# A change to a kernel

A Trainium2 kernel in raw Bass. Each change is traced through the code before it is run; then its result is given, and at the end why.

## The inputs

From the reference program:

~~~python
kernel_name = 'mk_flamingo_gated_d1_seqx_r8_0289f3'
~~~

The reference program's inputs, by name, type and shape:

~~~text
x: float32 [32, 64, 512]
ctx_4096: float32 [32, 64, 512]
fside_Bx32xSxS2_0: float32 [32, 32, 64, 64]
mask_BxSxS2_bk0: bool [32, 64, 64]
g_xattn: float32 [1]
g_ffn: float32 [1]
L0_xattn_Wq: float32 [512, 4096]
L0_xattn_Wk: float32 [512, 4096]
L0_xattn_Wv: float32 [512, 4096]
L0_xattn_Wo: float32 [4096, 512]
L0_ffn_weight: float32 [512, 512]
L0_ffn_bias: float32 [512]
L0_ffn_lora_A: float32 [3, 16, 512]
L0_ffn_lora_B: float32 [3, 512, 16]
L0_ffn_lora_start_indices: int32 [4]
~~~

## The kernel

This version passes the check below. Parts that the changes do not touch are left out, as marked.

~~~python
from contextlib import ExitStack
import numpy as np
import concourse.bass as bass
from concourse import mybir
F32 = mybir.dt.float32
F32R = mybir.dt.float32r
I32 = mybir.dt.int32
U8 = mybir.dt.uint8
ALU = mybir.AluOpType
ACT = mybir.ActivationFunctionType
X = mybir.AxisListType.X
P = 128
NB = 32
S = 64
D = 512
H = 32
DH = 128
NL = 3
R = 16
C = D // P
BLK = 512
BLOCKS = NB * S // BLK
PB = BLK // P
BATCHES = BLK // S
G = 4
GROUPS = BLOCKS * H // G
SLOTS = BLOCKS * H
LAST = SLOTS - 1
OT_BUFS = 5
BIAS_ROW = S
PAIR = 2 * P
SCALE = float(DH) ** -0.5
EPS = 1e-5
MASKED = -1e30
LEAD, FFN = 0, 1
FFN_SUMS, FFN_PIECES, FFN_TURNS, LORA, DENSE = (5, 6), (7, 8, 11, 12), (9, 10, 13, 14), (15, 16), (17, 18, 19, 20)
X_LOAD, LEAD_SUMS, LEAD_PIECES, LEAD_TURNS = 21, (22, 25), (23, 24, 27, 28), (25, 26, 29, 30)
LORA_PIECES = (5, 6)
def turn_at(n):
    b, s = divmod(n, H)
    if n < SLOTS and b > 0 and s in FFN_TURNS:
        return FFN, b - 1, FFN_TURNS.index(s)
    if n < SLOTS and b < BLOCKS - 1 and s in LEAD_TURNS:
        return LEAD, b + 1, LEAD_TURNS.index(s)
    return None
def sums_at(n):
    b, s = divmod(n, H)
    if n < SLOTS and b > 0 and s in FFN_SUMS:
        return FFN, b - 1, FFN_SUMS.index(s)
    if n < SLOTS and b < BLOCKS - 1 and s in LEAD_SUMS:
        return LEAD, b + 1, LEAD_SUMS.index(s)
    return None
def lora_at(n):
    b, s = divmod(n, H)
    return (b - 1, LORA.index(s)) if n < SLOTS and b > 0 and s in LORA else None
def dense_at(n):
    b, s = divmod(n, H)
    return (b - 1, DENSE.index(s)) if n < SLOTS and b > 0 and s in DENSE else None
def piece_at(n):
    b, s = divmod(n, H)
    if n < SLOTS and b == 0 and s in LORA_PIECES:
        return 2 + LORA_PIECES.index(s), "lora", LORA_PIECES.index(s)
    if n < SLOTS and b > 0 and s in FFN_PIECES:
        return 8 * b + FFN_PIECES.index(s), "dense", FFN_PIECES.index(s)
    if n < SLOTS and b < BLOCKS - 1 and s in LEAD_PIECES:
        return 8 * b + 4 + LEAD_PIECES.index(s), "context", LEAD_PIECES.index(s)
    return None
PIECES = 28
def run(norm, b):
    if norm == LEAD:
        return max(2 * b - 1, 0)
    return 2 * b + 2 if b < BLOCKS - 1 else 2 * BLOCKS - 1
def values_at(n):
    if n % G == G - 1 and n < LAST:
        return n // G + 1, (0, 1)
    if n % G == 0 and 0 < n < SLOTS:
        return n // G, (2, 3)
    return None
def output_at(n):
    if n % G in (1, 2) and n > G and n < SLOTS:
        return n // G - 1, (0, 1) if n % G == 1 else (2, 3)
    return None
# ... lines 83 to 95 left out
FIRST_JOBS = [("v", 0, t) for t in range(PB)] + [("turn", LEAD, 0, t) for t in range(PB)]
LAST_JOBS = ([("o", GROUPS - 1, t) for t in range(PB)] + [("turn", FFN, BLOCKS - 1, t) for t in range(PB)]
             + [("lora", BLOCKS - 1, p) for p in range(2)] + [("dense", BLOCKS - 1, t) for t in range(PB)])
ALL_JOBS = FIRST_JOBS + [j for n in range(SLOTS) for j in jobs_in(n)] + LAST_JOBS
NUMBER = {j: i for i, j in enumerate(ALL_JOBS)}
ROUNDED = {}
for _j in ALL_JOBS:
    if _j[0] in ("v", "turn"):
        ROUNDED[_j] = len(ROUNDED) + 1
def raw_count(n):
    return n if n <= LAST - 3 else n - 2
def flamingo_block(nc, x, ctxt, pair_bias, mask, wq, wk, wv, wo, g_xattn, g_ffn, wf, fbias, lora_a, lora_b,
                   lora_starts, lora_const, out):
    with ExitStack() as ctx:
        def sb(name, shape, dt=F32):
            return ctx.enter_context(nc.sbuf_tensor(name, shape, dt))
        def two(name, shape):
            return [sb(f"{name}_{p}", shape, F32R) for p in ("hi", "lo")]
        def pb(name):
            return ctx.enter_context(nc.psum_tensor(name, [P, 512], F32))
        def sem(name):
            return ctx.enter_context(nc.semaphore(name))
        xt = [two(f"xt{i}", [P, C, BLK]) for i in range(2)]
        ct = [two(f"ct{i}", [P, C, BLK]) for i in range(2)]
        acc = [sb(f"acc{i}", [P, PB, D]) for i in range(2)]
        raw_q, raw_k = sb("raw_q", [P, C, DH]), sb("raw_k", [P, C, DH])
        raw_vo = [sb(f"raw_vo{i}", [P, 512]) for i in range(2)]
        q_w, k_w = two("wq", [P, C, DH]), two("wk", [P, C, DH])
        v_w, o_w = two("wv", [P, C, G * DH]), two("wo", [P, G, D])
        qt = two("qt", [P, BLK])
        kt = sb("kt", [P, PB, 2, P], F32R)
        v = two("v", [P, 3, PB, G * DH // 2])
        ot = [two(f"ot{i}", [P, BLK]) for i in range(OT_BUFS)]
        pt = sb("pt", [P, PB, 2, P], F32R)
        raw_bias = [sb(f"raw_bias{i}", [P, 2, PB, S]) for i in range(2)]
        score = sb("score", [P, PB, S])
        attn = sb("attn", [P, BLK])
        prob = sb("prob", [P, PB, S])
# ... lines 134 to 140 left out
        row_kept = sb("row_kept", [P, BLOCKS * PB])
        a_w, b_w = two("a", [P, C, P]), two("b", [P, D])
        lora_u = sb("lora_u", [P, PAIR])
        stage = [sb(f"stage{i}", [P, 512]) for i in range(2)]
# ... lines 145 to 162 left out
        s_two = ctx.enter_context(nc.psum_tensor("s_two", [P, PB, 2, P], F32))
        pv_two = ctx.enter_context(nc.psum_tensor("pv_two", [P, PB, 2, P], F32))
        turned = pv_two[:, 0, :, :].rearrange("p a (c s) -> p (a c) s", s=S)
        raw_q_in, raw_k_in, mask_in, gate_in, g1_in, starts_in, const_in = (
            sem(f"{m}_in") for m in ("raw_q", "raw_k", "mask", "gate", "g1", "starts", "const"))
        raw_vo_in, stage_in, bias_in, lead_ct_in = (
            [sem(f"{m}_in{i}") for i in range(2)] for m in ("raw_vo", "stage", "bias", "lead_ct"))
        x_in, lead_wv_in, stored = ([sem(f"{m}{i}") for i in range(PB)] for m in ("x_in", "lead_wv_in", "stored"))
        q_ps, k_ps, s_ps, pv_ps, vo_ps = (sem(f"{m}_ps") for m in ("q", "k", "s", "pv", "vo"))
        q_hi, k_hi, vo_hi, pt_hi, ot_hi, wq_hi, wk_hi, wv_hi, wo_hi, stage_hi, lead_ct_hi, lora_hi = (
            sem(f"{m}_hi") for m in ("q", "k", "vo", "pt", "ot", "wq", "wk", "wv", "wo", "stage", "lead_ct", "lora"))
        q_lo, k_lo, pt_lo, ot_lo, wq_lo, wk_lo, wv_lo, wo_lo, stage_lo, lead_ct_lo, lora_lo = (
            sem(f"{m}_lo") for m in ("q", "k", "pt", "ot", "wq", "wk", "wv", "wo", "stage", "lead_ct", "lora"))
        vo_free, ot_b, ot_sum, acc_done = sem("vo_free"), sem("ot_b"), sem("ot_sum"), sem("acc_done")
        gate_done, exp_done, var_done, pow_done, bias_done = (
            sem(f"{m}_done") for m in ("gate", "exp", "var", "pow", "bias"))
        score_b_done, score_done, max_done, shift_done, sum_done, inv_done, rscale_done, prob_done = (
            sem(f"{m}_done") for m in ("score_b", "score", "max", "shift", "sum", "inv", "rscale", "prob"))
        stats_done, aggr_done, rstd_done, xn_done = (
            sem(f"{m}_done") for m in ("stats", "aggr", "rstd", "xn"))
        ident_done, zero_done, seg_done, mask_done, kept_done, half_done, row_done, pt_zero, square_done, turn_done = (
            sem(f"{m}_done") for m in ("ident", "zero", "seg", "mask", "kept", "half", "row", "pt_zero", "square", "turn"))
        def parts(pair, *at):
            return [p[at] for p in pair]
        def cols(i, n):
            return slice(i * n, (i + 1) * n)
        def by(bank, n):
            return bank[:, :].rearrange("p (a b) -> p a b", a=n)
        def flat(t):
            return t.rearrange("p a b -> p (a b)")
        def f32(part):
            return part.bitcast(F32)
        def v_at(part, g, t):
            return v[part][:, 0:g % 2 + 2:g % 2 + 1, t, :]
        def wait(eng, done, count):
            if count > 0:
                eng.wait_ge(done, count)
        def bank_of(job):
            return vo_bank[NUMBER[job] % 2]
        def k_part(part):
            return kt[:, :, part, :]
        def mm3(pe, to, left, right, first, last):
            pe.matmul(to, left[0], right[0], start=first, stop=False)
            pe.matmul(to, left[0], right[1], start=False, stop=False)
            return pe.matmul(to, left[1], right[0], start=False, stop=last)
        def both(pe, to, left, right):
            pe.matmul(to, left[0], right, start=True, stop=False)
            return pe.matmul(to[:, 0, :], left[1], right[:, 0], start=False, stop=True)
        block = ctx.enter_context(nc.Block())
        @block.sync
        def _(sp):
            def load(to, src, done):
                sp.dma_start(to, src).then_inc(done, 16)
            def head(m):
                wait(sp, wq_lo, m)
                load(flat(raw_q[:, :, :]), wq[m % H], raw_q_in)
                wait(sp, wk_lo, m)
                load(flat(raw_k[:, :, :]), wk[m % H], raw_k_in)
            def raw_pair(n):
                i, g = n % G, n // G
                for k in range(2):
                    if i in (1, 2) and g + 1 < GROUPS:
                        piece = 2 * (i - 1) + k
                        wait(sp, wo_lo, G * (g - 1) + 2 + k + 1 if i == 1 else 0)
                        wait(sp, wv_lo, G * (g + 1) + k + 1 if i == 2 else 0)
                        load(raw_vo[k][:, :], wv[C * ((g + 1) % (H // G)) + piece], raw_vo_in[k])
                    elif i == G - 1 and n < SLOTS:
                        wait(sp, wv_lo, min(G * (g + 1) + 2 + k + 1, G * GROUPS))
                        wait(sp, wo_lo, G * (g - 1) + 2 + k + 1)
                        load(raw_vo[k][:, :], wo[(G * g + k) % H], raw_vo_in[k])
                    elif i == 0 and n > 0:
                        sp.wait_ge(wo_lo, G * (g - 1) + k + 1)
                        load(raw_vo[k][:, :], wo[(G * (g - 1) + 2 + k) % H], raw_vo_in[k])
            def bias(m):
                wait(sp, score_b_done, 2 * m - 2)
                load(raw_bias[m % 2][:, :, :, :].rearrange("p a b c -> p (a b c)"), pair_bias[m], bias_in[m % 2])
            def piece(z):
                if z >= PIECES:
                    return
                b, s = divmod(z, 8)
                to, done = stage[z % 2], stage_in[z % 2]
                wait(sp, stage_lo, z - 1 if z >= 4 else 0)
                if z == 2:
                    sp.wait_ge(zero_done, 1)
                    sp.dma_start(by(to, C)[:, :, 0:NL * R], lora_a).then_inc(done, 16)
                elif z == 3:
                    sp.wait_ge(zero_done, 2)
                    sp.dma_start(to[0:NL * R, :], lora_b).then_inc(done, 16)
                    sp.dma_start(to[BIAS_ROW:BIAS_ROW + 1, :], fbias).then_inc(done, 16)
                elif s < 4:
                    load(to[:, :], wf[s], done)
                else:
                    load(to[:, :], ctxt[C * (b + 1) + s - 4], done)
            def store(b, t):
                sp.wait_ge(vo_free, NUMBER["dense", b, t] + 1)
                sp.dma_start(out[PB * b + t], acc[b % 2][:, t, :]).then_inc(stored[t], 16)
            for c in range(2):
                load(xn[c][:, :], ctxt[c], lead_ct_in[c])
                load(acc[0][:, c, :], x[c], x_in[c])
            for c in range(2):
                load(stage[c][:, :], ctxt[2 + c], stage_in[c])
                load(acc[0][:, 2 + c, :], x[2 + c], x_in[2 + c])
            sp.dma_start(mask_u8[:, :, :], mask).then_inc(mask_in, 16)
            bias(0)
            bias(1)
            head(1)
            raw_pair(1)
            piece(2)
            piece(3)
            for n in range(SLOTS):
                b, s = divmod(n, H)
                if n + 2 < SLOTS:
                    head(n + 2)
                if n % 2 == 0 and 2 <= n < SLOTS - 2:
                    bias(n // 2 + 1)
                if n > 0:
                    raw_pair(n + 1)
                at = piece_at(n)
                if at:
                    piece(at[0] + 2)
                if dense_at(n):
                    store(*dense_at(n))
                if s == X_LOAD and b < BLOCKS - 1:
                    if b == 0:
                        sp.wait_ge(wv_lo, C)
                    for t in range(PB):
                        wait(sp, stored[t], 16 * b)
                        load(acc[(b + 1) % 2][:, t, :], x[PB * (b + 1) + t], x_in[t])
            for t in range(PB):
                store(BLOCKS - 1, t)
            for t in range(PB):
                sp.wait_ge(stored[t], 16 * BLOCKS)
        @block.tensor
        def _(pe):
            def queries(n):
                b = n // H
                if n % H == 0:
                    pe.wait_ge(vo_free, NUMBER["turn", LEAD, b, PB - 1] + 1)
                pe.wait_ge(wq_lo, n + 1)
                wait(pe, q_lo, n)
                for c in range(C):
                    mm = mm3(pe, q_bank[:, :], parts(q_w, slice(None), c, slice(None)),
                             parts(xt[b % 2], slice(None), c, slice(None)), c == 0, c == C - 1)
                mm.then_inc(q_ps, 1)
            def keys(n):
                b = n // H
                pe.wait_ge(wk_lo, n + 1)
                wait(pe, k_lo, n)
                for c in range(C):
                    mm = mm3(pe, k_bank[:, :], parts(k_w, slice(None), c, slice(None)),
                             parts(ct[b % 2], slice(None), c, slice(None)), c == 0, c == C - 1)
                mm.then_inc(k_ps, 1)
            def context_ready(b):
                if b == 0:
                    pe.wait_ge(lead_ct_lo, 2)
                    pe.wait_ge(stage_lo, 2)
                else:
                    pe.wait_ge(stage_lo, 8 * b)
            def values(g, t):
                job, b = ("v", g, t), g // (H // G)
                if t == 0:
                    pe.wait_ge(wv_lo, C * (g + 1))
                    if g % (H // G) == 0:
                        context_ready(b)
                wait(pe, vo_free, NUMBER[job] - 1)
                for c in range(C):
                    mm = mm3(pe, bank_of(job)[:, :], parts(ct[b % 2], slice(None), c, cols(t, P)),
                             parts(v_w, slice(None), c, slice(None)), c == 0, c == C - 1)
                mm.then_inc(vo_ps, 1)
            def output(g, t):
                job = ("o", g, t)
                if t == 0:
                    pe.wait_ge(ot_lo, G * (g + 1))
                    pe.wait_ge(wo_lo, G * (g + 1))
                wait(pe, vo_free, NUMBER[job] - 1)
                for h in range(G):
                    mm = mm3(pe, bank_of(job)[:, :], parts(ot[(G * g + h) % OT_BUFS], slice(None), cols(t, P)),
                             parts(o_w, slice(None), h, slice(None)), h == 0, h == G - 1)
                mm.then_inc(vo_ps, 1)
            def main_job(n, k):
                if values_at(n):
                    g, tiles = values_at(n)
                    values(g, tiles[k])
                elif output_at(n):
                    g, tiles = output_at(n)
                    output(g, tiles[k])
            def scores(n):
                pe.wait_ge(q_lo, n + 1)
                pe.wait_ge(k_lo, n + 1)
                wait(pe, score_done, n)
                for m in range(PB):
                    mm = both(pe, s_two[:, m, :, :], parts(qt, slice(None), cols(m, P)), kt[:, m, :, :])
                mm.then_inc(s_ps, 1)
            def attention(n):
                g, h = divmod(n, G)
                pe.wait_ge(vo_free, NUMBER["v", g, PB - 1] + 1)
                pe.wait_ge(pt_lo, n + 1)
                wait(pe, ot_sum, n)
                for t in range(PB):
                    mm = both(pe, pv_two[:, t, :, :], parts(v, slice(None), h // 2 * (1 + g % 2), t, cols(h % 2, DH)), pt[:, t, :, :])
                mm.then_inc(pv_ps, 1)
            def turn(norm, b, t):
                job = ("turn", norm, b, t)
                pe.wait_ge(xn_done, PB * run(norm, b) + t + 1)
                wait(pe, vo_free, NUMBER[job] - 1)
                for c in range(C):
                    mm = pe.transpose(bank_of(job)[:, cols(c, P)], xn[t % 2][:, cols(c, P)], ident[:, :])
                mm.then_inc(vo_ps, 1)
            def lora_inner(b, p):
                job = ("lora", b, p)
                wait(pe, vo_free, max(NUMBER[job] - 1, NUMBER["turn", FFN, b, 2 * p + 1] + 1))
                if b == 0:
                    pe.wait_ge(stage_lo, 4)
                for c in range(C):
                    mm = mm3(pe, bank_of(job)[:, 0:PAIR], parts(a_w, slice(None), c, slice(None)),
                             parts(xt[b % 2], slice(None), c, cols(p, PAIR)), c == 0, c == C - 1)
                mm.then_inc(vo_ps, 1)
            def dense(b, t):
                job = ("dense", b, t)
                if t == 0:
                    pe.wait_ge(stage_lo, 8 * min(b + 1, BLOCKS - 1) + C)
                wait(pe, vo_free, NUMBER[job] - 1)
                f_w = ct[0 if b == BLOCKS - 1 else b % 2]
                for c in range(C):
                    mm3(pe, bank_of(job)[:, :], parts(xt[b % 2], slice(None), c, cols(t, P)),
                        parts(f_w, slice(None), c, slice(None)), c == 0, False)
                pe.wait_ge(lora_lo, 2 * b + t // 2 + 1)
                mm3(pe, bank_of(job)[:, :], parts(lo_t, slice(None), t // 2, cols(t % 2, P)),
                    parts(b_w, slice(None), slice(None)), False, True).then_inc(vo_ps, 1)
            def slot(n):
                if n > 0:
                    queries(n)
                    keys(n)
                    main_job(n, 0)
                    main_job(n, 1)
                if turn_at(n):
                    turn(*turn_at(n))
                if lora_at(n):
                    lora_inner(*lora_at(n))
                if dense_at(n):
                    dense(*dense_at(n))
                scores(n)
                if n > 0:
                    attention(n - 1)
# ... lines 407 to 413 left out
            for n in range(SLOTS):
                slot(n)
            attention(LAST)
            for t in range(PB):
                output(GROUPS - 1, t)
            for t in range(PB):
                turn(FFN, BLOCKS - 1, t)
            for p in range(2):
                lora_inner(BLOCKS - 1, p)
            for t in range(PB):
                dense(BLOCKS - 1, t)
        @block.scalar
        def _(act):
            def hi(to, src, done, func=ACT.Copy):
                act.activation(to, src, func).then_inc(done, 1)
            def weights_q(m):
                act.wait_ge(raw_q_in, 16 * (m + 1))
                wait(act, q_ps, m)
                hi(q_w[0][:, :, :], raw_q[:, :, :], wq_hi)
            def weights_k(m):
                act.wait_ge(raw_k_in, 16 * (m + 1))
                wait(act, k_ps, m)
                hi(k_w[0][:, :, :], raw_k[:, :, :], wk_hi)
            def weights_vo(n):
                i, g = n % G, n // G
                for k in range(2):
                    if i in (1, 2) and g + 1 < GROUPS:
                        act.wait_ge(raw_vo_in[k], 16 * raw_count(n))
                        act.wait_ge(vo_ps, NUMBER["v", g, PB - 1] + 1)
                        hi(v_w[0][:, 2 * (i - 1) + k, :], raw_vo[k][:, :], wv_hi)
                    elif i == G - 1 or (i == 0 and n > 0):
                        of = g if i == G - 1 else g - 1
                        act.wait_ge(raw_vo_in[k], 16 * raw_count(n))
                        if of > 0:
                            act.wait_ge(vo_ps, NUMBER["o", of - 1, PB - 1] + 1)
                        hi(o_w[0][:, k if i == G - 1 else 2 + k, :], raw_vo[k][:, :], wo_hi)
            def queries(n):
                wait(act, s_ps, n)
                act.wait_ge(q_ps, n + 1)
                hi(qt[0][:, :], q_bank[:, :], q_hi)
            def keys(n):
                wait(act, s_ps, n)
                act.wait_ge(k_ps, n + 1)
                hi(k_part(0), by(k_bank, PB), k_hi)
            def values(g, t):
                job = ("v", g, t)
                wait(act, pv_ps, G * (g - 1) + 2)
                act.wait_ge(vo_ps, NUMBER[job] + 1)
                hi(v_at(0, g, t), by(bank_of(job), 2), vo_hi)
            def main_job(n, k):
                if values_at(n):
                    g, tiles = values_at(n)
                    values(g, tiles[k])
            def probabilities(n):
                if n == 0:
                    act.wait_ge(pt_zero, PB)
                wait(act, pv_ps, n)
                act.wait_ge(turn_done, n + 1)
                for r in range(2):
                    rows = cols(r, S)
                    last = act.activation(pt[rows, :, 0, rows], turned[rows, :, :], ACT.Copy)
                last.then_inc(pt_hi, 1)
            def attention_half(n):
                wait(act, ot_lo, n)
                act.wait_ge(pv_ps, n + 1)
                act.activation(by(attn, PB), pv_two[:, :, 1, :], ACT.Copy).then_inc(ot_b, 1)
            def attention(n):
                if n >= OT_BUFS:
                    act.wait_ge(vo_ps, NUMBER["o", (n - OT_BUFS) // G, PB - 1] + 1)
                act.wait_ge(ot_sum, n + 1)
                hi(ot[n % OT_BUFS][0][:, :], attn[:, :], ot_hi)
            def exps(n):
                wait(act, turn_done, n)
                act.wait_ge(shift_done, n + 1)
                hi(prob[:, :, :], score[:, :, :], exp_done, ACT.Exp)
            def turn(norm, b, t):
                job = ("turn", norm, b, t)
                act.wait_ge(vo_ps, NUMBER[job] + 1)
                hi(xt[b % 2][0][:, :, cols(t, P)], by(bank_of(job), C), vo_hi)
            def piece(n):
                z, what, c = piece_at(n)
                b = n // H
                act.wait_ge(stage_in[z % 2], 16 * (z // 2 + 1 + (z % 2 if z >= 3 else 0)))
                if what == "lora":
                    to = a_w[0][:, :, :] if c == 0 else b_w[0][:, :]
                    hi(to, by(stage[0], C) if c == 0 else stage[1][:, :], stage_hi)
                elif what == "dense":
                    hi(ct[(b - 1) % 2][0][:, c, :], stage[z % 2][:, :], stage_hi)
                else:
                    if b > 0 and c == 0:
                        act.wait_ge(vo_ps, NUMBER["dense", b - 1, PB - 1] + 1)
                    hi(ct[(b + 1) % 2][0][:, c, :], stage[z % 2][:, :], stage_hi)
            def lora(b, p):
                act.wait_ge(vo_free, NUMBER["lora", b, p] + 1)
                hi(lo_t[0][:, p, :], lora_u[:, :], lora_hi)
            def slot(n):
                if n > 0:
                    queries(n)
                if n < LAST:
                    weights_q(n + 1)
                weights_vo(n)
                if n > 0:
                    keys(n)
                if n < LAST:
                    weights_k(n + 1)
                if n > 0:
                    probabilities(n - 1)
                if piece_at(n):
                    piece(n)
                if n > 0:
                    main_job(n, 0)
                    main_job(n, 1)
                if turn_at(n):
                    turn(*turn_at(n))
                if lora_at(n):
                    lora(*lora_at(n))
                if n > 0:
                    attention_half(n - 1)
                exps(n)
                if n > 0:
                    attention(n - 1)
            def load(to, src, done):
                act.dma_start(to, src).then_inc(done, 16)
            for c in range(C):
# ... lines 538 to 544 left out
            for c in range(C):
# ... lines 546 to 551 left out
                act.wait_ge(lead_wv_in[c], 16)
                hi(v_w[0][:, c, :], acc[1][:, c, :], wv_hi)
            weights_k(0)
            weights_q(0)
# ... lines 556 to 558 left out
            for t in range(PB):
                values(0, t)
            keys(0)
            for t in range(PB):
                turn(LEAD, 0, t)
            queries(0)
            for n in range(SLOTS):
                slot(n)
            probabilities(LAST)
            weights_vo(SLOTS)
            attention_half(LAST)
            attention(LAST)
            for t in range(PB):
                turn(FFN, BLOCKS - 1, t)
            for p in range(2):
                lora(BLOCKS - 1, p)
        @block.vector
        def _(dve):
            def lo(to, src, of, done):
                dve.tensor_tensor(to, src, f32(of), ALU.subtract).then_inc(done, 1)
            def queries(n):
                dve.wait_ge(q_hi, n + 1)
                lo(qt[1][:, :], q_bank[:, :], qt[0][:, :], q_lo)
            def keys(n):
                dve.wait_ge(k_hi, n + 1)
                lo(k_part(1), by(k_bank, PB), k_part(0), k_lo)
            def weights_o(n, k):
                i, g = n % G, n // G
                if i == G - 1:
                    dve.wait_ge(wo_hi, G * g + k + 1)
                    lo(o_w[1][:, k, :], raw_vo[k][:, :], o_w[0][:, k, :], wo_lo)
                elif i == 0 and n > 0:
                    dve.wait_ge(wo_hi, G * (g - 1) + 2 + k + 1)
                    lo(o_w[1][:, 2 + k, :], raw_vo[k][:, :], o_w[0][:, 2 + k, :], wo_lo)
            def values(g, t):
                job = ("v", g, t)
                dve.wait_ge(vo_hi, ROUNDED[job])
                lo(v_at(1, g, t), by(bank_of(job), 2), v_at(0, g, t), vo_free)
            def output(g, t):
                job, b = ("o", g, t), g // (H // G)
                dve.wait_ge(vo_ps, NUMBER[job] + 1)
                if g % (H // G) > 0:
                    dve.wait_ge(vo_free, NUMBER["o", g - 1, t] + 1)
                dve.tensor_tensor(acc[b % 2][:, t, :], bank_of(job)[:, :], acc[b % 2][:, t, :],
                                  ALU.add).then_inc(vo_free, 1)
            def main_job(n, k):
                if values_at(n):
                    g, tiles = values_at(n)
                    values(g, tiles[k])
                elif output_at(n):
                    g, tiles = output_at(n)
                    output(g, tiles[k])
            def transposes(n):
                dve.wait_ge(prob_done, n + 1)
                dve.transpose(turned[:, :, :], prob[:, :, :]).then_inc(square_done, 1)
                dve.wait_ge(square_done, n + 1)
                for a in range(2):
                    for i in range(2):
                        of, to = cols(2 * a + i, S // 2), cols(2 * a + 1 - i, S // 2)
                        last = dve.transpose(turned[to, :, cols(i, S // 2)], prob[of, :, cols(1 - i, S // 2)])
                last.then_inc(turn_done, 1)
            def rest_of_probabilities(n):
                dve.wait_ge(pt_hi, n + 1)
                for r in range(2):
                    rows = cols(r, S)
                    last = dve.tensor_tensor(pt[rows, :, 1, rows], turned[rows, :, :], f32(pt[rows, :, 0, rows]),
                                             ALU.subtract)
                last.then_inc(pt_lo, 1)
            def scores(n):
                m = n // 2
                dve.wait_ge(bias_done, n + 1)
                wait(dve, exp_done, n)
                dve.wait_ge(s_ps, n + 1)
                for part, plus, done in ((1, raw_bias[m % 2][:, n % 2, :, :], score_b_done),
# ... lines 633 to 641 left out
            def attention(n):
                dve.wait_ge(ot_b, n + 1)
                dve.tensor_tensor(by(attn, PB), pv_two[:, :, 0, :], by(attn, PB), ALU.add).then_inc(ot_sum, 1)
            def row_scales(n):
                dve.wait_ge(exp_done, n + 1)
                dve.tensor_reduce(row_sum[:, :], prob[:, :, :], X, ALU.add).then_inc(sum_done, 1)
                dve.wait_ge(sum_done, n + 1)
                dve.reciprocal(row_inv[:, :], row_sum[:, :]).then_inc(inv_done, 1)
            def statistics(norm, b, pair):
                r, tiles = run(norm, b), (2 * pair, 2 * pair + 1)
                for t in tiles:
                    if norm == LEAD:
                        dve.wait_ge(x_in[t], 16 * (b + 1))
                    else:
                        dve.wait_ge(vo_free, NUMBER["o", H // G * (b + 1) - 1, t] + 1)
                    dve.bn_stats(stats[:, t, :], acc[b % 2][:, t, :]).then_inc(stats_done, 1)
                dve.wait_ge(stats_done, PB * r + 2 * pair + 2)
                for t in tiles:
                    dve.bn_aggr(mean_var[:, t, :], stats[:, t, :]).then_inc(aggr_done, 1)
            def normalise(norm, b, t):
                r = run(norm, b)
                dve.wait_ge(rstd_done, 2 * r + t // 2 + 1)
                if t >= 2:
                    dve.wait_ge(vo_ps, NUMBER["turn", norm, b, t - 2] + 1)
                elif r > 0:
                    before = [job for job in ALL_JOBS if job[0] == "turn" and run(job[1], job[2]) == r - 1]
                    dve.wait_ge(vo_ps, NUMBER[before[t + 2]] + 1)
                dve.tensor_scalar(xn[t % 2][:, :], acc[b % 2][:, t, :], mean_var[:, t, 0:1], rstd[:, t:t + 1],
                                  ALU.subtract, ALU.mult).then_inc(xn_done, 1)
            def turn(norm, b, t):
                job, at = ("turn", norm, b, t), (slice(None), slice(None), cols(t, P))
                dve.wait_ge(vo_hi, ROUNDED[job])
                lo(xt[b % 2][1][at], by(bank_of(job), C), xt[b % 2][0][at], vo_free)
            def lora_gate(b, p):
                job, rows = ("lora", b, p), slice(0, S)
                dve.wait_ge(vo_ps, NUMBER[job] + 1)
                dve.wait_ge(seg_done, 2 * NL + 3)
                dve.wait_ge(row_done, 2)
                wait(dve, lora_lo, 2 * b + p)
                batches = use[rows, cols(2 * b + p, PAIR // S)]
                dve.tensor_tensor(lora_u[rows, :].rearrange("p (b s) -> p b s", s=S),
                                  bank_of(job)[rows, 0:PAIR].rearrange("p (b s) -> p b s", s=S),
                                  batches.unsqueeze(2).to_broadcast([S, PAIR // S, S]), ALU.mult).then_inc(vo_free, 1)
            def lora_rest(b, p):
                dve.wait_ge(lora_hi, 2 * b + p + 1)
                lo(lo_t[1][:, p, :], lora_u[:, :], lo_t[0][:, p, :], lora_lo)
            def dense(b, t):
                job = ("dense", b, t)
                dve.wait_ge(vo_ps, NUMBER[job] + 1)
                dve.tensor_tensor(acc[b % 2][:, t, :], bank_of(job)[:, :], acc[b % 2][:, t, :],
                                  ALU.add).then_inc(vo_free, 1)
# ... lines 693 to 714 left out
            def slot(n):
                if n > 0:
                    queries(n)
                    weights_o(n, 0)
                    transposes(n - 1)
                    keys(n)
                    rest_of_probabilities(n - 1)
                    weights_o(n, 1)
                if sums_at(n):
                    statistics(*sums_at(n))
                if turn_at(n):
                    normalise(*turn_at(n))
                if n > 0:
                    main_job(n, 0)
                    main_job(n, 1)
                if turn_at(n):
                    turn(*turn_at(n))
                if lora_at(n):
                    lora_gate(*lora_at(n))
                if dense_at(n):
                    dense(*dense_at(n))
                scores(n)
                if n > 0:
                    attention(n - 1)
                if lora_at(n):
                    lora_rest(*lora_at(n))
                row_scales(n)
# ... lines 742 to 762 left out
            queries(0)
            dve.wait_ge(mask_in, 16)
            dve.tensor_reduce(row_kept[:, :], mask_u8[:, :, :], X, ALU.max).then_inc(kept_done, 1)
            dve.wait_ge(kept_done, 1)
            constants()
            for n in range(SLOTS):
                slot(n)
            transposes(LAST)
            rest_of_probabilities(LAST)
            weights_o(SLOTS, 0)
            weights_o(SLOTS, 1)
            attention(LAST)
            for pair in range(2):
                output(GROUPS - 1, 2 * pair)
                output(GROUPS - 1, 2 * pair + 1)
                statistics(FFN, BLOCKS - 1, pair)
            normalise(FFN, BLOCKS - 1, 0)
            normalise(FFN, BLOCKS - 1, 1)
            for t in range(PB):
                turn(FFN, BLOCKS - 1, t)
# ... lines 783 to 790 left out
        def _(pool):
            def lo(to, src, of, done):
                pool.tensor_tensor(to, src, f32(of), ALU.subtract).then_inc(done, 1)
            def weights_q(m):
                pool.wait_ge(wq_hi, m + 1)
                lo(q_w[1][:, :, :], raw_q[:, :, :], q_w[0][:, :, :], wq_lo)
            def weights_k(m):
                pool.wait_ge(wk_hi, m + 1)
                lo(k_w[1][:, :, :], raw_k[:, :, :], k_w[0][:, :, :], wk_lo)
            def weights_v(n):
                i, g = n % G, n // G
                if i in (1, 2) and g + 1 < GROUPS:
                    for k in range(2):
                        c = 2 * (i - 1) + k
                        pool.wait_ge(wv_hi, C * (g + 1) + c + 1)
                        lo(v_w[1][:, c, :], raw_vo[k][:, :], v_w[0][:, c, :], wv_lo)
            def deviations(norm, b, pair):
                r, at = run(norm, b), (slice(None), cols(pair, 2))
                pool.wait_ge(half_done, 1)
                pool.wait_ge(aggr_done, PB * r + 2 * pair + 2)
                pool.tensor_scalar(var_eps[at], mean_var[:, cols(pair, 2), 1], EPS, None, ALU.add).then_inc(var_done, 1)
                pool.wait_ge(var_done, 2 * r + pair + 1)
                if norm == LEAD:
                    pool.tensor_tensor(rstd[at], var_eps[at], minus_half[at], ALU.pow).then_inc(rstd_done, 1)
                else:
                    pool.tensor_tensor(rstd[at], var_eps[at], minus_half[at], ALU.pow).then_inc(pow_done, 1)
                    pool.wait_ge(pow_done, 2 * b + pair + 1)
                    pool.tensor_scalar(rstd[at], rstd[at], gate[:, 1:2], None, ALU.mult).then_inc(rstd_done, 1)
            def masks(b):
                pool.tensor_scalar(mask_add[:, :, :], mask_u8[:, cols(b, PB), :], -1.0, -MASKED, ALU.add,
                                   ALU.mult).then_inc(mask_done, 1)
                pool.wait_ge(mask_done, b + 1)
            def add_bias(n):
                m = n // 2
                at = raw_bias[m % 2][:, n % 2, :, :]
                pool.wait_ge(bias_in[m % 2], 16 * (m // 2 + 1))
                pool.tensor_tensor(at, at, mask_add[:, :, :], ALU.add).then_inc(bias_done, 1)
            def piece(n):
                z, what, c = piece_at(n)
                b = n // H
                pool.wait_ge(stage_hi, z + 1)
                if what == "lora":
                    if c == 0:
                        lo(a_w[1][:, :, :], by(stage[0], C), a_w[0][:, :, :], stage_lo)
                    else:
                        lo(b_w[1][:, :], stage[1][:, :], b_w[0][:, :], stage_lo)
                else:
                    to = ct[(b - 1) % 2] if what == "dense" else ct[(b + 1) % 2]
                    lo(to[1][:, c, :], stage[z % 2][:, :], to[0][:, c, :], stage_lo)
            def rest_of_probabilities(n):
                pool.wait_ge(pt_hi, n + 1)
                for r in range(2):
                    rows = cols(r, S)
                    last = pool.tensor_tensor(pt[rows, :, 1, rows], turned[rows, :, :], f32(pt[rows, :, 0, rows]),
                                              ALU.subtract)
                last.then_inc(pt_lo, 1)
            def shift(n):
                pool.wait_ge(max_done, n + 1)
                pool.tensor_tensor(score[:, :, :], score[:, :, :],
                                   row_max[:, :].unsqueeze(2).to_broadcast([P, PB, S]),
                                   ALU.subtract).then_inc(shift_done, 1)
            def attention(n):
                pool.wait_ge(ot_hi, n + 1)
                lo(ot[n % OT_BUFS][1][:, :], attn[:, :], ot[n % OT_BUFS][0][:, :], ot_lo)
            def probabilities(n):
                pool.wait_ge(kept_done, 2)
                pool.wait_ge(inv_done, n + 1)
                pool.tensor_tensor(row_scale[:, :], row_inv[:, :], kept_gate[:, cols(n // H, PB)],
                                   ALU.mult).then_inc(rscale_done, 1)
                pool.wait_ge(rscale_done, n + 1)
                pool.tensor_tensor(prob[:, :, :], prob[:, :, :],
                                   row_scale[:, :].unsqueeze(2).to_broadcast([P, PB, S]), ALU.mult).then_inc(prob_done, 1)
            def slot(n):
                if n % H == 0:
                    masks(n // H)
                add_bias(n)
                if n < LAST:
                    weights_q(n + 1)
                    weights_k(n + 1)
                weights_v(n)
                if piece_at(n):
                    piece(n)
                if sums_at(n):
                    deviations(*sums_at(n))
                shift(n)
                if n > 0:
                    attention(n - 1)
                probabilities(n)
# ... lines 879 to 895 left out
_OUTS = [((NB, S, D), "float32")]
def kernel(**inputs):
# ... lines 898 to 902 left out
    def by_head(w):
        return w.reshape(C, P, H, DH).transpose(2, 1, 0, 3).reshape(H, P, C * DH)
    bias = a["fside_Bx32xSxS2_0"].reshape(BLOCKS, PB, 2, H // 2, 2, S, S)
    mask = a["mask_BxSxS2_bk0"].reshape(BLOCKS, PB, 2, S, S)
    arrays = {
# ... lines 908 to 922 left out
        "lora_const": _np.concatenate([_np.tile(_np.arange(NB, dtype=_np.float32), (P, 1)),
# ... lines 924 to 927 left out
    args = [nc.dram_tensor(k, v.shape, _mybir.dt.from_np(v.dtype), kind="ExternalInput").ap()
            for k, v in arrays.items()]
    args.append(nc.dram_tensor("out_0", (BLOCKS * PB, P, D), _mybir.dt.float32, kind="ExternalOutput").ap())
# ... lines 931 to 934 left out
~~~

## The check

Each version is built for the chip and then run in the instruction-level simulator with its race detector on. The run must end, and the outputs must be finite and agree with the reference within bounds. A version can fail by a data race, a semaphore race, a deadlock, NaN or inf, wrong values, a read of memory that it has not written, or a refusal by the build. The simulator fills memory that was never written with NaN and refuses most reads of bytes that still belong to an earlier tile.

## Change 1, to the kernel above

~~~diff
--- before.py
+++ after.py
@@ -24,6 +24,7 @@
 BATCHES = BLK // S
 G = 4
 GROUPS = BLOCKS * H // G
+FIRST_GROUPS = H // G
 SLOTS = BLOCKS * H
 LAST = SLOTS - 1
 OT_BUFS = 5
@@ -103,7 +104,7 @@
     if _j[0] in ("v", "turn"):
         ROUNDED[_j] = len(ROUNDED) + 1
 def raw_count(n):
-    return n if n <= LAST - 3 else n - 2
+    return n if n <= H - G else n - 2
 def flamingo_block(nc, x, ctxt, pair_bias, mask, wq, wk, wv, wo, g_xattn, g_ffn, wf, fbias, lora_a, lora_b,
                    lora_starts, lora_const, out):
     with ExitStack() as ctx:
@@ -120,8 +121,14 @@
         acc = [sb(f"acc{i}", [P, PB, D]) for i in range(2)]
         raw_q, raw_k = sb("raw_q", [P, C, DH]), sb("raw_k", [P, C, DH])
         raw_vo = [sb(f"raw_vo{i}", [P, 512]) for i in range(2)]
-        q_w, k_w = two("wq", [P, C, DH]), two("wk", [P, C, DH])
-        v_w, o_w = two("wv", [P, C, G * DH]), two("wo", [P, G, D])
+        q_both, k_both = (sb(f"w{m}", [P, 2, C, DH], F32R) for m in "qk")
+        v_both, o_both = sb("wv", [P, C, 2, G * DH], F32R), sb("wo", [P, G, 2, D], F32R)
+        q_w, k_w = ([both[:, p, :, :] for p in range(2)] for both in (q_both, k_both))
+        v_w, o_w = ([both[:, :, p, :] for p in range(2)] for both in (v_both, o_both))
+        wq_split, wk_split = (nc.dram_tensor(f"w{m}_split", [H, P, 2 * C * DH], F32R, kind="Internal").ap()
+                              for m in "qk")
+        wv_split, wo_split = (nc.dram_tensor(f"w{m}_split", [FIRST_GROUPS * G, P, 2 * D], F32R, kind="Internal").ap()
+                              for m in "vo")
         qt = two("qt", [P, BLK])
         kt = sb("kt", [P, PB, 2, P], F32R)
         v = two("v", [P, 3, PB, G * DH // 2])
@@ -173,6 +180,8 @@
             sem(f"{m}_hi") for m in ("q", "k", "vo", "pt", "ot", "wq", "wk", "wv", "wo", "stage", "lead_ct", "lora"))
         q_lo, k_lo, pt_lo, ot_lo, wq_lo, wk_lo, wv_lo, wo_lo, stage_lo, lead_ct_lo, lora_lo = (
             sem(f"{m}_lo") for m in ("q", "k", "pt", "ot", "wq", "wk", "wv", "wo", "stage", "lead_ct", "lora"))
+        wq_saved, wk_saved, wv_saved, wo_saved, wq_back, wk_back, wv_back, wo_back = (
+            sem(f"w{m}_{w}") for w in ("saved", "back") for m in "qkvo")
         vo_free, ot_b, ot_sum, acc_done = sem("vo_free"), sem("ot_b"), sem("ot_sum"), sem("acc_done")
         gate_done, exp_done, var_done, pow_done, bias_done = (
             sem(f"{m}_done") for m in ("gate", "exp", "var", "pow", "bias"))
@@ -213,26 +222,66 @@
         def _(sp):
             def load(to, src, done):
                 sp.dma_start(to, src).then_inc(done, 16)
+            def all_of(both):
+                return both[:, :, :, :].rearrange("p a b c -> p (a b c)")
             def head(m):
-                wait(sp, wq_lo, m)
-                load(flat(raw_q[:, :, :]), wq[m % H], raw_q_in)
-                wait(sp, wk_lo, m)
-                load(flat(raw_k[:, :, :]), wk[m % H], raw_k_in)
+                if 2 <= m <= H:
+                    sp.wait_ge(wq_lo, m)
+                    load(wq_split[m - 1], all_of(q_both), wq_saved)
+                if m < H:
+                    load(flat(raw_q[:, :, :]), wq[m], raw_q_in)
+                if 2 <= m <= H:
+                    sp.wait_ge(wk_lo, m)
+                    load(wk_split[m - 1], all_of(k_both), wk_saved)
+                if m < H:
+                    load(flat(raw_k[:, :, :]), wk[m], raw_k_in)
+            def head_back(n):
+                if n == H:
+                    sp.wait_ge(wq_saved, 16 * H)
+                    sp.wait_ge(wk_saved, 16 * H)
+                sp.wait_ge(q_ps, n)
+                load(all_of(q_both), wq_split[n % H], wq_back)
+                sp.wait_ge(k_ps, n)
+                load(all_of(k_both), wk_split[n % H], wk_back)
+            def save_pair(n):
+                i, g = n % G, n // G
+                for k in range(2):
+                    if i in (1, 2) and g + 1 < FIRST_GROUPS:
+                        c = 2 * (i - 1) + k
+                        sp.wait_ge(wv_lo, C * (g + 1) + c + 1)
+                        load(wv_split[C * (g + 1) + c], flat(v_both[:, c, :, :]), wv_saved)
+                    elif i in (G - 1, 0) and 0 < n <= H:
+                        of, h = (g, k) if i == G - 1 else (g - 1, 2 + k)
+                        sp.wait_ge(wo_lo, G * of + h + 1)
+                        load(wo_split[G * of + h], flat(o_both[:, h, :, :]), wo_saved)
+            def pair_back(n):
+                i, g = n % G, n // G
+                for k in range(2):
+                    if i in (1, 2) and FIRST_GROUPS <= g + 1 < GROUPS:
+                        c = 2 * (i - 1) + k
+                        sp.wait_ge(wv_saved, 16 * C * FIRST_GROUPS)
+                        sp.wait_ge(vo_ps, NUMBER["v", g, PB - 1] + 1)
+                        load(flat(v_both[:, c, :, :]), wv_split[C * ((g + 1) % FIRST_GROUPS) + c], wv_back)
+                    elif i in (G - 1, 0) and n > H:
+                        of, h = (g, k) if i == G - 1 else (g - 1, 2 + k)
+                        sp.wait_ge(wo_saved, 16 * G * FIRST_GROUPS)
+                        sp.wait_ge(vo_ps, NUMBER["o", of - 1, PB - 1] + 1)
+                        load(flat(o_both[:, h, :, :]), wo_split[G * (of % FIRST_GROUPS) + h], wo_back)
             def raw_pair(n):
                 i, g = n % G, n // G
                 for k in range(2):
-                    if i in (1, 2) and g + 1 < GROUPS:
+                    if i in (1, 2) and g + 1 < FIRST_GROUPS:
                         piece = 2 * (i - 1) + k
                         wait(sp, wo_lo, G * (g - 1) + 2 + k + 1 if i == 1 else 0)
                         wait(sp, wv_lo, G * (g + 1) + k + 1 if i == 2 else 0)
-                        load(raw_vo[k][:, :], wv[C * ((g + 1) % (H // G)) + piece], raw_vo_in[k])
-                    elif i == G - 1 and n < SLOTS:
-                        wait(sp, wv_lo, min(G * (g + 1) + 2 + k + 1, G * GROUPS))
+                        load(raw_vo[k][:, :], wv[C * (g + 1) + piece], raw_vo_in[k])
+                    elif i == G - 1 and n < H:
+                        wait(sp, wv_lo, min(G * (g + 1) + 2 + k + 1, G * FIRST_GROUPS))
                         wait(sp, wo_lo, G * (g - 1) + 2 + k + 1)
-                        load(raw_vo[k][:, :], wo[(G * g + k) % H], raw_vo_in[k])
-                    elif i == 0 and n > 0:
+                        load(raw_vo[k][:, :], wo[G * g + k], raw_vo_in[k])
+                    elif i == 0 and 0 < n <= H:
                         sp.wait_ge(wo_lo, G * (g - 1) + k + 1)
-                        load(raw_vo[k][:, :], wo[(G * (g - 1) + 2 + k) % H], raw_vo_in[k])
+                        load(raw_vo[k][:, :], wo[G * (g - 1) + 2 + k], raw_vo_in[k])
             def bias(m):
                 wait(sp, score_b_done, 2 * m - 2)
                 load(raw_bias[m % 2][:, :, :, :].rearrange("p a b c -> p (a b c)"), pair_bias[m], bias_in[m % 2])
@@ -269,10 +318,22 @@
             raw_pair(1)
             piece(2)
             piece(3)
+            sp.wait_ge(wq_lo, 1)
+            load(wq_split[0], all_of(q_both), wq_saved)
+            sp.wait_ge(wk_lo, 1)
+            load(wk_split[0], all_of(k_both), wk_saved)
+            sp.wait_ge(wv_lo, C)
+            for c in range(C):
+                load(wv_split[c], flat(v_both[:, c, :, :]), wv_saved)
             for n in range(SLOTS):
                 b, s = divmod(n, H)
-                if n + 2 < SLOTS:
+                if n > 0:
+                    save_pair(n - 1)
+                if n + 2 <= H:
                     head(n + 2)
+                if H <= n + 1 < SLOTS:
+                    head_back(n + 1)
+                    pair_back(n)
                 if n % 2 == 0 and 2 <= n < SLOTS - 2:
                     bias(n // 2 + 1)
                 if n > 0:
@@ -298,7 +359,10 @@
                 b = n // H
                 if n % H == 0:
                     pe.wait_ge(vo_free, NUMBER["turn", LEAD, b, PB - 1] + 1)
-                pe.wait_ge(wq_lo, n + 1)
+                if n < H:
+                    pe.wait_ge(wq_lo, n + 1)
+                else:
+                    pe.wait_ge(wq_back, 16 * (n - H + 1))
                 wait(pe, q_lo, n)
                 for c in range(C):
                     mm = mm3(pe, q_bank[:, :], parts(q_w, slice(None), c, slice(None)),
@@ -306,7 +370,10 @@
                 mm.then_inc(q_ps, 1)
             def keys(n):
                 b = n // H
-                pe.wait_ge(wk_lo, n + 1)
+                if n < H:
+                    pe.wait_ge(wk_lo, n + 1)
+                else:
+                    pe.wait_ge(wk_back, 16 * (n - H + 1))
                 wait(pe, k_lo, n)
                 for c in range(C):
                     mm = mm3(pe, k_bank[:, :], parts(k_w, slice(None), c, slice(None)),
@@ -321,7 +388,10 @@
             def values(g, t):
                 job, b = ("v", g, t), g // (H // G)
                 if t == 0:
-                    pe.wait_ge(wv_lo, C * (g + 1))
+                    if g < FIRST_GROUPS:
+                        pe.wait_ge(wv_lo, C * (g + 1))
+                    else:
+                        pe.wait_ge(wv_back, 16 * C * (g - FIRST_GROUPS + 1))
                     if g % (H // G) == 0:
                         context_ready(b)
                 wait(pe, vo_free, NUMBER[job] - 1)
@@ -333,7 +403,10 @@
                 job = ("o", g, t)
                 if t == 0:
                     pe.wait_ge(ot_lo, G * (g + 1))
-                    pe.wait_ge(wo_lo, G * (g + 1))
+                    if g < FIRST_GROUPS:
+                        pe.wait_ge(wo_lo, G * (g + 1))
+                    else:
+                        pe.wait_ge(wo_back, 16 * G * (g - FIRST_GROUPS + 1))
                 wait(pe, vo_free, NUMBER[job] - 1)
                 for h in range(G):
                     mm = mm3(pe, bank_of(job)[:, :], parts(ot[(G * g + h) % OT_BUFS], slice(None), cols(t, P)),
@@ -429,20 +502,24 @@
             def weights_q(m):
                 act.wait_ge(raw_q_in, 16 * (m + 1))
                 wait(act, q_ps, m)
+                wait(act, wq_saved, 16 * m)
                 hi(q_w[0][:, :, :], raw_q[:, :, :], wq_hi)
             def weights_k(m):
                 act.wait_ge(raw_k_in, 16 * (m + 1))
                 wait(act, k_ps, m)
+                wait(act, wk_saved, 16 * m)
                 hi(k_w[0][:, :, :], raw_k[:, :, :], wk_hi)
             def weights_vo(n):
                 i, g = n % G, n // G
                 for k in range(2):
-                    if i in (1, 2) and g + 1 < GROUPS:
+                    if i in (1, 2) and g + 1 < FIRST_GROUPS:
+                        act.wait_ge(wv_saved, 16 * C * (g + 1))
                         act.wait_ge(raw_vo_in[k], 16 * raw_count(n))
                         act.wait_ge(vo_ps, NUMBER["v", g, PB - 1] + 1)
                         hi(v_w[0][:, 2 * (i - 1) + k, :], raw_vo[k][:, :], wv_hi)
-                    elif i == G - 1 or (i == 0 and n > 0):
+                    elif i in (G - 1, 0) and 0 < n <= H:
                         of = g if i == G - 1 else g - 1
+                        wait(act, wo_saved, 16 * G * of)
                         act.wait_ge(raw_vo_in[k], 16 * raw_count(n))
                         if of > 0:
                             act.wait_ge(vo_ps, NUMBER["o", of - 1, PB - 1] + 1)
@@ -509,12 +586,12 @@
             def slot(n):
                 if n > 0:
                     queries(n)
-                if n < LAST:
+                if n + 1 < H:
                     weights_q(n + 1)
                 weights_vo(n)
                 if n > 0:
                     keys(n)
-                if n < LAST:
+                if n + 1 < H:
                     weights_k(n + 1)
                 if n > 0:
                     probabilities(n - 1)
@@ -565,7 +642,6 @@
             for n in range(SLOTS):
                 slot(n)
             probabilities(LAST)
-            weights_vo(SLOTS)
             attention_half(LAST)
             attention(LAST)
             for t in range(PB):
@@ -584,10 +660,10 @@
                 lo(k_part(1), by(k_bank, PB), k_part(0), k_lo)
             def weights_o(n, k):
                 i, g = n % G, n // G
-                if i == G - 1:
+                if i == G - 1 and n < H:
                     dve.wait_ge(wo_hi, G * g + k + 1)
                     lo(o_w[1][:, k, :], raw_vo[k][:, :], o_w[0][:, k, :], wo_lo)
-                elif i == 0 and n > 0:
+                elif i == 0 and 0 < n <= H:
                     dve.wait_ge(wo_hi, G * (g - 1) + 2 + k + 1)
                     lo(o_w[1][:, 2 + k, :], raw_vo[k][:, :], o_w[0][:, 2 + k, :], wo_lo)
             def values(g, t):
@@ -769,8 +845,6 @@
                 slot(n)
             transposes(LAST)
             rest_of_probabilities(LAST)
-            weights_o(SLOTS, 0)
-            weights_o(SLOTS, 1)
             attention(LAST)
             for pair in range(2):
                 output(GROUPS - 1, 2 * pair)
@@ -799,7 +873,7 @@
                 lo(k_w[1][:, :, :], raw_k[:, :, :], k_w[0][:, :, :], wk_lo)
             def weights_v(n):
                 i, g = n % G, n // G
-                if i in (1, 2) and g + 1 < GROUPS:
+                if i in (1, 2) and g + 1 < FIRST_GROUPS:
                     for k in range(2):
                         c = 2 * (i - 1) + k
                         pool.wait_ge(wv_hi, C * (g + 1) + c + 1)
@@ -864,7 +938,7 @@
                 if n % H == 0:
                     masks(n // H)
                 add_bias(n)
-                if n < LAST:
+                if n + 1 < H:
                     weights_q(n + 1)
                     weights_k(n + 1)
                 weights_v(n)
~~~

### Trace

1. The hunks, in order.
- `FIRST_GROUPS = H // G` is 32/4 = 8. The other constants: BLOCKS 4, SLOTS 128, LAST 127, GROUPS 32, C = PB = G = 4.
- `raw_count` moves its break to `H - G` = 28.
- The `q_w, k_w, v_w, o_w` pairs become views of joint SBUF tensors, and four Internal DRAM tensors `w*_split` are added.
- Eight semaphores are added, `w*_saved` and `w*_back`.
- SP: `head` is rewritten; `head_back`, `save_pair` and `pair_back` are new; `raw_pair` is limited to the first block.
- SP prelude and loop: saves of head 0 and group 0, then per-slot calls.
- PE: `queries`, `keys`, `values` and `output` wait on `*_back` after the first block.
- ACT: waits on `*_saved`; weight splitting stops after block 0; `weights_vo(SLOTS)` goes.
- DVE and Pool: the same limits; the two `weights_o(SLOTS, k)` calls go.

2. Views and storage. `q_both` is `[P, 2, C, DH]`, and `[:, p, :, :]` has the old shape. `v_both[:, c, :, :]` is 2·512 elements, equal to the `2 * D` row of `wv_split`. The weight tiles keep their total bytes, and the split copies lie in DRAM. `parts(q_w, slice(None), c, slice(None))` still indexes three dimensions. Both sides of each save and return are F32R, so no cast is asked of a DMA issued from SP. Shapes close.

3. `raw_count`. Loads into `raw_vo[k]` occur at n = 1..28 without a gap, since i in (1, 2) needs g ≤ 6. At 29 and 30, g+1 = 8, so there is none. Then 31 and 32 make loads 29 and 30. `n - 2` gives 29 and 30. For n = 31 the wait on `wv_lo` is min(34+k+1, 32) = 32, and 4 + 7·4 = 32 increments exist. This closes.

4. `head`, first trip. Is `raw_q` still protected when head 1 is loaded? Formerly `wait(sp, wq_lo, m)` came before every load, so `head(1)` waited for `wq_lo` 1, that is, for Pool to have read head 0 out of `raw_q`. Now the wait sits under `if 2 <= m <= H:`. For m = 1 it is skipped, and `if m < H: load(flat(raw_q[:, :, :]), wq[m], raw_q_in)` runs at once. The same holds for `raw_k` and `wk_lo`.

5. Does an earlier SP line hold it? Before `head(1)` SP issues the loads of `xn`, `acc[0]` and `stage`, the mask load, `bias(0)` and `bias(1)`. Their waits are `wait(sp, score_b_done, -2)` and `0`, and `wait` drops counts that are not positive. The added `sp.wait_ge(wq_lo, 1)` stands after `head(1)`, `raw_pair(1)`, `piece(2)` and `piece(3)`, so it cannot hold a load already issued.

6. Is there a head 0 in `raw_q` to be harmed? ACT calls `weights_k(0)` and `weights_q(0)`, which wait for `raw_q_in` and `raw_k_in` ≥ 16 and read these buffers. m = 1 waits for 32, so a separate 16 for head 0 is counted. Its load is in left-out lines, but the printed readers are enough: ACT's `hi(q_w[0][:, :, :], raw_q[:, :, :], wq_hi)` reads the bytes that head 1's DMA writes, with no edge between them. The Trainium skill's DMA page says that DMAs are not ordered by queue or engine and that only a completion semaphore orders them. Hence head 1's write races head 0's load and both splitting reads. Beside it, the two DMAs share `raw_q_in`, so the wait for 16 can be met by increments of either; that page warns of two DMAs in flight on one semaphore.

7. Later trips of `head`. m = 2 waits `wq_lo` 2, saves head 1, then loads head 2; ACT holds `weights_q(2)` on `wq_saved` 32. m = 32 saves head 31 and loads nothing. Saves of one stream are serial through this chain. These trips close; only m = 1 lost its wait.

8. Saves of v and o. `weights_vo(1)` waits `wv_saved` 64, all of group 0. At i = 2 the earlier wait has already passed. For o, `wo_saved` 16·4·of covers every earlier group. `save_pair(31)` runs at SP slot 32 and `save_pair(32)` at slot 33, for 32 saves and 512 in all. This closes.

9. `pair_back`, middle trip. Who loads v group 8? Its branch needs n = 29 and 30 (g = 7). The call sits under `if H <= n + 1 < SLOTS:`, whose first n is 31. So `pair_back(29)` and `pair_back(30)` are never called. `values_at(31)` gives group 8, and PE waits `wv_back` 16·4·1 = 64 with nothing issued.

10. Does SP reach a later load that supplies it? At SP slot 31, `head_back(32)` needs `q_ps` 32 and `k_ps` 32, which PE supplies in slot 31 before `main_job`. `pair_back(31)` does nothing, as n > 32 is false. At SP slot 32, `head_back(33)` waits `q_ps` 33, that is, PE's `queries(32)`, which is behind the stuck `values(8, 0)`. The next v load, `pair_back(33)`, is behind that. PE and SP would wait on each other for ever.

11. Last trip. `pair_back(127)` is excluded by `n + 1 < SLOTS`, and `pair_back(128)` lies outside the loop. Group 31's four o pieces would not come back either, while `output(31, 0)` waits `wo_back` 16·4·24. This is a second hang behind the first.

12. `head_back` itself: it waits `q_ps` n, so the n earlier query products have read `q_both`, and `wq_saved` 512 covers all saved heads at n = 32. This closes.

13. Weighing. Two faults are certain: the unordered load of head 1 in the prelude, and the missing v return at slot 31. The first is met within the opening loads, some thirty slots ahead of the hang. Within it, the conflicting data write comes before that DMA's own increment, so the forecast is a report of a data race on `raw_q` or `raw_k`, with the shared `raw_q_in` count as its nearest rival and the hang after both.

Verdict before the run: it fails with a data race (chance of passing: 2 in 100).

### Result

The version was refused by the build.

~~~text
ValueError: only gpsimd can initiate dmas that cast (dtypes that differ, or float32r to float32r), but attempted to cast in_=AP(tensor=SBTensorHandle(name='wq', shape=VecI64([128, 2, 4, 128]), dtype=dt.float32r, base_partition=0, manual_sbuf_range=None, manual_base_name=None, donated_from=None), offset=0, ap=[[1024, 128], [1, 1024]], const_val=None, runtime_checks=(), dep_tracking_offset=None) to out=AP(tensor=DRamTensorHandle(name='wq_split', shape=VecI64([32, 128, 1024]), dtype=dt.float32r, base_partition=0, manual_sbuf_range=None, manual_base_name=None, donated_from=None), offset=0, ap=[[1024, 128], [1, 1024]], const_val=None, runtime_checks=(), dep_tracking_offset=None)
  line 1005, in kernel: flamingo_block(nc, *args)
  line 221, in flamingo_block: @block.sync
  line 322, in _: load(wq_split[0], all_of(q_both), wq_saved)
  line 224, in load: sp.dma_start(to, src).then_inc(done, 16)
~~~

## Trying a fix

The message says that SP may not start a DMA from float32r to float32r, because that counts as a cast. Step 2 took equal dtypes to be a plain copy. `load(wq_split[0], all_of(q_both), wq_saved)` is only the first such DMA issued; every save and return of q, k, v and o has the same form. The change set it off by adding DMAs from SP between F32R tiles and `w*_split` tensors declared F32R. A repair can move the same bits as a plain copy from SP: F32 in DRAM and an F32 view of the SBUF side, at all seven copy forms. The patch also mends what steps 4 to 6 and 9 to 11 found: `head(1)` regains its waits, `pair_back(n)` runs in every slot, and `pair_back(SLOTS)` follows the loop.

~~~diff
--- before.py
+++ after.py
@@ -126,7 +126,7 @@
         q_w, k_w = ([both[:, p, :, :] for p in range(2)] for both in (q_both, k_both))
         v_w, o_w = ([both[:, :, p, :] for p in range(2)] for both in (v_both, o_both))
-        wq_split, wk_split = (nc.dram_tensor(f"w{m}_split", [H, P, 2 * C * DH], F32R, kind="Internal").ap()
+        wq_split, wk_split = (nc.dram_tensor(f"w{m}_split", [H, P, 2 * C * DH], F32, kind="Internal").ap()
                               for m in "qk")
-        wv_split, wo_split = (nc.dram_tensor(f"w{m}_split", [FIRST_GROUPS * G, P, 2 * D], F32R, kind="Internal").ap()
+        wv_split, wo_split = (nc.dram_tensor(f"w{m}_split", [FIRST_GROUPS * G, P, 2 * D], F32, kind="Internal").ap()
                               for m in "vo")
         qt = two("qt", [P, BLK])
@@ -224,13 +224,13 @@
                 sp.dma_start(to, src).then_inc(done, 16)
             def all_of(both):
-                return both[:, :, :, :].rearrange("p a b c -> p (a b c)")
+                return f32(both[:, :, :, :].rearrange("p a b c -> p (a b c)"))
             def head(m):
+                sp.wait_ge(wq_lo, m)
                 if 2 <= m <= H:
-                    sp.wait_ge(wq_lo, m)
                     load(wq_split[m - 1], all_of(q_both), wq_saved)
                 if m < H:
                     load(flat(raw_q[:, :, :]), wq[m], raw_q_in)
+                sp.wait_ge(wk_lo, m)
                 if 2 <= m <= H:
-                    sp.wait_ge(wk_lo, m)
                     load(wk_split[m - 1], all_of(k_both), wk_saved)
                 if m < H:
@@ -250,9 +250,9 @@
                         c = 2 * (i - 1) + k
                         sp.wait_ge(wv_lo, C * (g + 1) + c + 1)
-                        load(wv_split[C * (g + 1) + c], flat(v_both[:, c, :, :]), wv_saved)
+                        load(wv_split[C * (g + 1) + c], f32(flat(v_both[:, c, :, :])), wv_saved)
                     elif i in (G - 1, 0) and 0 < n <= H:
                         of, h = (g, k) if i == G - 1 else (g - 1, 2 + k)
                         sp.wait_ge(wo_lo, G * of + h + 1)
-                        load(wo_split[G * of + h], flat(o_both[:, h, :, :]), wo_saved)
+                        load(wo_split[G * of + h], f32(flat(o_both[:, h, :, :])), wo_saved)
             def pair_back(n):
                 i, g = n % G, n // G
@@ -262,10 +262,10 @@
                         sp.wait_ge(wv_saved, 16 * C * FIRST_GROUPS)
                         sp.wait_ge(vo_ps, NUMBER["v", g, PB - 1] + 1)
-                        load(flat(v_both[:, c, :, :]), wv_split[C * ((g + 1) % FIRST_GROUPS) + c], wv_back)
+                        load(f32(flat(v_both[:, c, :, :])), wv_split[C * ((g + 1) % FIRST_GROUPS) + c], wv_back)
                     elif i in (G - 1, 0) and n > H:
                         of, h = (g, k) if i == G - 1 else (g - 1, 2 + k)
                         sp.wait_ge(wo_saved, 16 * G * FIRST_GROUPS)
                         sp.wait_ge(vo_ps, NUMBER["o", of - 1, PB - 1] + 1)
-                        load(flat(o_both[:, h, :, :]), wo_split[G * (of % FIRST_GROUPS) + h], wo_back)
+                        load(f32(flat(o_both[:, h, :, :])), wo_split[G * (of % FIRST_GROUPS) + h], wo_back)
             def raw_pair(n):
                 i, g = n % G, n // G
@@ -325,5 +325,5 @@
             sp.wait_ge(wv_lo, C)
             for c in range(C):
-                load(wv_split[c], flat(v_both[:, c, :, :]), wv_saved)
+                load(wv_split[c], f32(flat(v_both[:, c, :, :])), wv_saved)
             for n in range(SLOTS):
                 b, s = divmod(n, H)
@@ -334,5 +334,5 @@
                 if H <= n + 1 < SLOTS:
                     head_back(n + 1)
-                    pair_back(n)
+                pair_back(n)
                 if n % 2 == 0 and 2 <= n < SLOTS - 2:
                     bias(n // 2 + 1)
@@ -350,4 +350,5 @@
                         wait(sp, stored[t], 16 * b)
                         load(acc[(b + 1) % 2][:, t, :], x[PB * (b + 1) + t], x_in[t])
+            pair_back(SLOTS)
             for t in range(PB):
                 store(BLOCKS - 1, t)
~~~

Both sides of each copy are now F32, so nothing is cast and the split bits return unchanged. The v returns start at slot 29, and 24 groups of four give `wo_back` its last 1536. The waits on `vo_ps` trail PE, so no cycle appears. The main risk is that a build rule wants these writers of a float32r matmul operand to name that dtype; a race in the return path, hidden until now, weighs less. Chance of passing: 66 in 100.

The patched version passed the check.

The pass confirms that F32 at both ends removes the refusal and that the version as a whole runs to its end with right values; it was not run on a chip. The patch cures the fault for the check and keeps the saves and returns. No run tested alone the waits in `head` or the calls of `pair_back`. "all seven copy forms" is wrong: eleven printed `load` calls move split weights, six of them through `all_of`.

## Why change 1 failed

The deciding rule is in the message and in the Trainium skill's DMA page: a float32r source is read as float32, so a float32r destination always casts, and a DMA that casts must come from GpSimd. The returns fall under the same rule as the saves. Before the change the split weights never left SBUF: in the printed lines compute engines wrote them, and SP loaded the unsplit weights only into the raw tiles and the `stage` tiles, which are F32, so no printed SP load of a weight asked for a cast.

On a chip. The build refuses this version, so no program exists and nothing reaches a chip.

The trace in hindsight. Step 2 went wrong: "Both sides of each save and return are F32R, so no cast is asked of a DMA issued from SP." Equal dtypes were assumed to mean no cast. The DMA page's feature table says the opposite for a float32r destination. The printed code also held a hint: before the change, no printed SP load goes to a tile that the printed lines declare F32R, and in the printed lines the F32R tiles are written only by compute engines.

Step 13 therefore ranked two run-time faults with no build refusal among them. The deciding steps on those two, 4 to 6 for `head(1)` and 9 to 11 for the missing v and o returns, hold by the printed lines, but neither fault was ever shown by a run, since the refusal came first. The patched version mends both, so its pass does not show what either would have reported.

To carry over. When a change adds a DMA that touches float32r tensors, check the destination's dtype and the issuing engine first: a float32r destination counts as a cast even from a float32r source, and only gpsimd may issue it. Viewing both ends as float32 makes it a plain copy.
